# A change to a kernel

A Trainium2 kernel in raw Bass. Each change is traced through the code before it is run; then its result is given, and at the end why.

## The kernel

This version passes the check below. Parts that the changes do not touch are left out, as marked.

~~~python
import math
from contextlib import ExitStack
import numpy as np
import concourse.bass as bass
from concourse import mybir
F32 = mybir.dt.float32
F32R = mybir.dt.float32r
ALU = mybir.AluOpType
ACT = mybir.ActivationFunctionType
AX = mybir.AxisListType
P = 128
D = 512
DC = D // P
BATCH, SEQ = 2, 512
TOK = BATCH * SEQ
TT = TOK // P
QT = SEQ // P
KVH0, G0, HD0 = 8, 4, 128
SCALE0 = float(HD0) ** -0.5
WQ0, WK0, WV0, WO0 = 0, 2048, 2560, 3072
WCOLS = 5120
KVH1, G1, HD1 = 8, 4, 16
SCALE1 = 0.25
# ... lines 24 to 30 stand in the diff
INT0, INT1 = 1792, 1376
NT0 = INT0 // P
NT1 = -(-INT1 // P)
# ... lines 34 to 36 left out
DROPPED = -1.6e38
TAKEN = -3.0e38
EPS = 1e-5
SPLIT_PASSES = ((0, 0), (0, 1), (1, 0))
def build_kernel(nc, x, attn0_w, ffn0_w, mean_w, attn1_w, ffn1_w, ad_rows, quant, consts, rope0, rope1, out):
    ctx = ExitStack()
    with ctx:
        def sem(name):
            return ctx.enter_context(nc.semaphore(name))
        with nc.sbuf_tensor("XT", [P, 8192], F32R) as XT:
            pass
        XT1 = ctx.enter_context(nc.sbuf_tensor("XT1", [P, 4096], F32R))
        SG = ctx.enter_context(nc.sbuf_tensor("SG", [P, 8192], mybir.dt.bfloat16))
        AF = ctx.enter_context(nc.sbuf_tensor("AF", [P, 19300], F32))
        with nc.sbuf_tensor("AR", [P, 25600], F32R) as AR:
            pass
        AR1 = ctx.enter_context(nc.sbuf_tensor("AR1", [P, 10240], F32R))
        BF = ctx.enter_context(nc.sbuf_tensor("BF", [P, 15360], F32))
        PS = ctx.enter_context(nc.psum_tensor("PS", [P, 8, 512], F32))
        scr = nc.dram_tensor("rope_scratch", (BATCH, 5, 2, P, SEQ), F32, kind="Internal").ap()
        def f32(view):
            return view.bitcast(F32)
        y = AF[:, 0:4096].rearrange("p (t d) -> p t d", t=TT)
        ident = AF[:, 4096:4224]
# ... lines 61 to 73 left out
        base = 4608
# ... lines 75 to 106 left out
        hT = AR[:, 6144:10240].rearrange("p (r s k) -> p r s k", r=2, s=2)
        W1 = {"q": AR1[:, 0:4096].rearrange("p (s h c k) -> p s h c k", s=2, h=4, c=DC),
              "k": AR1[:, 4096:5120].rearrange("p (s c k) -> p s c k", s=2, c=DC),
# ... lines 110 to 116 stand in the diff
        S1 = [AF[:, base:base + 8192].rearrange("p (h k) -> p h k", h=16),
# ... lines 118 to 149 stand in the diff
        s_x = sem("s_x")
        s_out = sem("s_out")
        def wait(eng, s, v):
            if isinstance(v, int) and v <= 0:
                return
            eng.wait_ge(s, v)
        def mm3(dst, lhs, rhs, n, flags=True, more=False, first=True):
# ... lines 157 to 166 left out
        def turn_pe(pe, k):
            for t in range(TT):
                pe.wait_ge(T["fed"], TT * k + t + 1)
                wait(pe, T["low"], TT * k + t - 1 if t >= 2 else TT * k)
# ... lines 171 to 173 left out
            pe.wait_ge(T["low"], TT * (k + 1))
        def turn_act(act, k):
            for t in range(TT):
                act.wait_ge(T["turned"], TT * k + t + 1)
                nc.scalar.activation(xT[:, 0, :, t * P:(t + 1) * P],
                                     PS[:, t % 2, :].rearrange("p (c k) -> p c k", c=DC),
                                     ACT.Copy).then_inc(T["high"], 1)
        def turn_dve(dve, k, t):
            dve.wait_ge(T["high"], TT * k + t + 1)
            nc.vector.tensor_tensor(xT[:, 1, :, t * P:(t + 1) * P],
                                    PS[:, t % 2, :].rearrange("p (c k) -> p c k", c=DC),
                                    f32(xT[:, 0, :, t * P:(t + 1) * P]), ALU.subtract).then_inc(T["low"], 1)
        def norm_stats(dve, k, place, t, sem_added, n_added):
            dve.wait_ge(sem_added, n_added)
            nc.vector.bn_stats(stats[:, t, :], y[:, t, :]).then_inc(N["stats"], 1)
            dve.wait_ge(N["stats"], TT * (k - 1) + place + 1)
            nc.vector.bn_aggr(mv[:, t, :], stats[:, t, :]).then_inc(N["aggr"], 1)
        def norm_dve(dve, k, turns=True, meanwhile=lambda: None):
            a, v = TT * (k - 1), 6 * (k - 1)
            dve.wait_ge(N["aggr"], a + TT)
            nc.vector.tensor_scalar(var, mv[:, :, 1], EPS, None, ALU.add).then_inc(N["var"], 1)
# ... lines 195 to 202 left out
            nc.vector.tensor_scalar(nwt, nwt, -0.5, 1.5, ALU.mult, ALU.add).then_inc(N["var"], 1)
# ... lines 204 to 206 left out
            for t in range(TT):
                nc.vector.tensor_scalar(y[:, t, :], y[:, t, :], mv[:, t, 0:1], rstd[:, t:t + 1],
                                        ALU.subtract, ALU.mult).then_inc(T["fed"], 1)
# ... lines 210 to 226 left out
        def w_piece(kind, h, layer1=False):
            if layer1:
                src, dst = w_piece(kind, h)
# ... lines 230 to 237 left out
        def split_hi(act, A, kind, g, h=0):
            src, dst = w_piece(kind, h, A is not A0)
# ... lines 240 to 250 left out
        def split_lo(pool, A, kind, g, h=0):
            src, dst = w_piece(kind, h, A is not A0)
# ... lines 253 to 256 left out
        def upcoming(g, u, last_group):
            b, j = u // QT, (u + 1) % QT
            step = 1 if j > 0 else 2
# ... lines 260 to 311 left out
        def pe_attn0(pe):
            def body(g, first, last_group):
                for u in range(NU):
# ... lines 315 to 320 left out
                    for h in range(G0):
                        dst = PS[:, h // 2, (h % 2) * 256 + lo * P:(h % 2) * 256 + 256]
# ... lines 323 to 378 left out
        def act_attn0(act):
# ... lines 380 to 397 left out
            def mean_abs(g, s):
                act.wait_ge(A0["mean_d"], 6 * g + s + 1)
                wait(act, A0["mean_sum"], 6 * (g - 1) + s + 1 + 1)
                nc.scalar.activation(mch[:, s % 2, 0, :], mch[:, s % 2, 0, :], ACT.Abs,
                                     accum_out=part[:, s:s + 1]).then_inc(A0["mean_abs"], 1)
# ... lines 403 to 417 left out
            def body(g, first, last_group):
                for u in range(NU):
# ... lines 420 to 431 left out
                    for h in range(G0):
                        sl = Sm[:, u % 2, h, k0 * P:256]
                        last = nc.scalar.activation(sl, sl, ACT.Exp, bias=negmax[:, h:h + 1], scale=SCALE0,
                                                    accum_out=rsum[:, h:h + 1])
# ... lines 436 to 455 left out
        def pool_attn0(pool):
# ... lines 457 to 459 left out
            def pnorm(n, i):
# ... lines 461 to 506 left out
        def dve_attn0(dve):
# ... lines 508 to 548 left out
            def body(g, first, last_group):
                for u in range(NU):
# ... lines 551 to 560 left out
                    src = PS[:, 0:2, :].rearrange("p a (h k) -> p (a h) k", h=2)[:, :, k0 * P:256]
# ... lines 562 to 699 left out
        def ffn_sign(act, F, j, s):
            act.wait_ge(F["d"], j + 1)
            nc.scalar.activation(raww[:, s, 0], raww[:, s, 0], ACT.Sign).then_inc(F["sign"], 1)
        def ffn_w13_hi(act, F, j, s):
            act.wait_ge(F["w"], j + 1)
            wait(act, F["gate"], 2 * (j - 1))
            nc.scalar.activation(W13[:, s, 0].rearrange("p m c k -> p (m c k)"), raww[:, s, 0, 0:1024],
                                 ACT.Copy).then_inc(F["w13_hi"], 1)
# ... lines 708 to 714 left out
        def act_ffn(act, F, nt, diff):
# ... lines 716 to 720 left out
            def w2_hi(j, s):
                wait(act, F["down"], TT * (j - 1))
                nc.scalar.activation(W2[:, s, 0], raww[:, s, 0, 1024:1536], ACT.Copy).then_inc(F["w2_hi"], 1)
            def silu(j, b, tile_scale):
                act.wait_ge(F["gate"], 2 * j + b + 1)
                wait(act, F["h"], 2 * (j - 1) + b + 1)
                nc.scalar.activation(sg[:, b], PS[:, 2 * b, :], ACT.Silu, scale=tile_scale).then_inc(F["silu"], 1)
            def h_hi(j, s, b):
                act.wait_ge(F["h"], 2 * j + b + 1)
                wait(act, F["down"], TT * (j - 1))
                nc.scalar.activation(hT[:, s, 0, b * SEQ:(b + 1) * SEQ], hh[:, b], ACT.Copy).then_inc(F["h_hi"], 1)
# ... lines 732 to 746 left out
        def dve_ffn(dve, F, nt, diff, k):
# ... lines 748 to 759 left out
            def yadd(j, t):
                dve.wait_ge(F["down"], TT * j + t + 1)
                nc.vector.tensor_tensor(y[:, t, :], PS[:, 4 + t % 4, :], y[:, t, :], ALU.add).then_inc(F["yadd"], 1)
# ... lines 763 to 777 left out
        def pe_ffn(pe, F, nt):
# ... lines 779 to 792 left out
            def body(j, s, first):
                gate(j, s, 0)
                gate(j, s, 1)
                if not first:
                    down(j - 1, 1 - s)
# ... lines 798 to 805 stand in the diff
        NB = 2 * TT
        TILES1 = [0, 1, 2, 3, 5, 6, 7, 4]
        def tile_of(x):
            n = x // 2
            i = TILES1[n] % QT if x < NB else 0
            return n, i, x % 2, (i + 1) * P
        def before(x):
# ... lines 813 to 818 stand in the diff
            assert NT0 % 2 == 0 and WO0 == 2 * FCOLS
            sp.wait_ge(F0["w2_lo"], NT0 - 1)
            sp.dma_start(raw[:, 0:WO0], attn1_w[:, 0:WO0]).then_inc(A1["raw_qkv"], 16)
            sp.wait_ge(F0["yadd"], TT * NT0)
# ... lines 823 to 829 stand in the diff
                sp.wait_ge(R1["lo"], r + 1)
                for s in range(2):
                    sp.dma_start(scr[b, j, s], f32(rq[:, r % 2, s, :])).then_inc(A1[f"stored{r % 2}"], 16)
# ... lines 833 to 853 stand in the diff
                b, j = r // 5, r % 5
                if j < 4:
# ... lines 856 to 864 left out
                    continue
                pe.wait_ge(A1["wv_lo"], 1)
# ... lines 867 to 885 stand in the diff
                for kb in range(i + 1):
                    tn = tcount(x, q, kb)
                    wait(pe, A1["pt"], tn - 1)
                    for h in range(G1):
# ... lines 890 to 895 left out
            def product(x, q, kb):
                n, i, hf, W = tile_of(x)
                tn = tcount(x, q, kb)
                kv = 4 * hf + q
                pe.wait_ge(A1["pt"], tn + 1)
                if kv == 0 and kb == 0:
                    pe.wait_ge(A1["vz"], n // QT + 1)
# ... lines 903 to 906 left out
            def project(n):
                pe.wait_ge(A1["wo_lo"], 1)
                pe.wait_ge(A1["o_lo"], n + 1)
                wait(pe, A1["yadd"], n)
                mm3(PS[:, 7, :], lambda a, c: OT1[:, a, c, :], lambda m, c: W1["o"][:, m, c, :], G1)\
# ... lines 912 to 917 stand in the diff
                    project((xp - 1) // 2)
                if 0 <= xp < NB and tile_of(xp)[1] > 0:
                    pe.wait_ge(A1["cut"], before(xp) + 1)
                    nc.tensor.matmul(PS[:, 7, 0:1], ones, flag_row, start=True, stop=True)\
# ... lines 922 to 934 left out
        def act_attn1(act):
            split_hi(act, A1, "o", 0)
            def swap(r):
                src = PS[:, 6 + r % 2, :]
# ... lines 939 to 941 left out
                nc.scalar.activation(qs[64:128, r % 2, :], src[0:64, :], ACT.Copy).then_inc(R1["swap"], 1)
            swap(0)
            for r in range(NI):
# ... lines 945 to 948 left out
                nc.scalar.activation(rq[:, r % 2, 0, :], rot, ACT.Copy).then_inc(R1["hi"], 1)
                t = r - 2
                if t < 0:
                    continue
# ... lines 953 to 977 stand in the diff
                n, i, hf, W = tile_of(x)
                act.wait_ge(A1["nmax"], x + 1)
                un = 4 * x + q
                if un >= 2:
                    xx, qq = (x, q - 2) if q >= 2 else (x - 1, q + 2)
                    act.wait_ge(A1["turned"], tcount(xx, qq, tile_of(xx)[1]) + 1)
                for h in range(G1):
                    hd = 4 * q + h
                    kw = {} if i > 0 else {"accum_out": rsum1[:, hd:hd + 1]}
# ... lines 987 to 1010 stand in the diff
                    n = (x - 3) // 2
                    act.wait_ge(A1["pv"], tcount(x - 1, 0, 0))
# ... lines 1013 to 1036 stand in the diff
            for k in ("k", "v", "o"):
                split_lo(pool, A1, k, 0)
            pool.wait_ge(A1["tables"], 16)
# ... lines 1040 to 1042 left out
            def norm(x, q):
                n, i, hf, W = tile_of(x)
                pool.wait_ge(A1["rinv"], 4 * x + q + 1)
# ... lines 1046 to 1068 stand in the diff
            dve.wait_ge(A1["tables"], 16)
            def cos(r):
                dve.wait_ge(R1["swap"], r + 1)
# ... lines 1072 to 1074 left out
            for r in range(NI):
# ... lines 1076 to 1079 left out
                v.tensor_tensor(rot, tcos, qs[:, r % 2, :], ALU.add).then_inc(R1["rot"], 1)
                if r + 1 < NI:
                    cos(r + 1)
                dve.wait_ge(R1["hi"], r + 1)
                v.tensor_tensor(rq[:, r % 2, 1, :], rot, f32(rq[:, r % 2, 0, :]), ALU.subtract)\
# ... lines 1085 to 1095 stand in the diff
                dve.wait_ge(A1["tiny"], tiny[0])
            def evac(x, q):
                n, i, hf, W = tile_of(x)
                if x >= 2:
                    dve.wait_ge(A1["exp"], 4 * (x - 2) + q + 1)
# ... lines 1101 to 1116 stand in the diff
                    return
                N = stat_keys(i)
                dve.wait_ge(A1["stat"], 16 * before(x) + 16)
                me, mo, ve, vo = (stat6[:, :, k] for k in (1, 4, 2, 5))
                step(v.tensor_tensor(st["msum"], me, mo, ALU.add))
# ... lines 1122 to 1130 left out
                step(v.tensor_scalar(st["step"], st["spread"], ztab[:, i - 1:i], None, ALU.mult))
                step(v.tensor_scalar(st["nslope"], st["spread"], ztab[:, 2 + i:3 + i], None, ALU.mult))
                v.scalar_tensor_tensor(st["nthr"][:, x % 2], st["msum"], -0.5, st["step"], ALU.mult, ALU.add)\
                    .then_inc(A1["thr"], 1)
            def update(x, r):
# ... lines 1136 to 1142 stand in the diff
                    step(v.tensor_tensor(st["drop"], before_a, a, ALU.subtract))
                    step(v.tensor_tensor(st["scaled"], st["step"], st["drop"], ALU.mult))
                    step(v.scalar_tensor_tensor(st["scaled"], st["nslope"], PRIOR, st["scaled"], ALU.mult, ALU.add))
                    step(v.tensor_tensor(st["square"], st["drop"], st["drop"], ALU.mult))
                    step(v.tensor_scalar(st["square"], st["square"], PRIOR, None, ALU.add))
                    step(v.reciprocal(st["square"], st["square"]))
                    step(v.tensor_tensor(st["scaled"], st["scaled"], st["square"], ALU.mult))
                    step(v.tensor_scalar(st["err"], a, aim, None, ALU.subtract))
                    step(v.tensor_tensor(st["step"], st["scaled"], st["err"], ALU.mult))
# ... lines 1152 to 1193 stand in the diff
                step(v.tensor_copy(flag_int, PS[0:1, 7, 0:1]))
                good = dve.value_load(flag_int)
# ... lines 1196 to 1202 stand in the diff
                            v.max(best[:, h, 0:8], wk)
                            dve.drain()
                            v.match_replace(wk, best[:, h, 0:8], wk, TAKEN)
# ... lines 1206 to 1212 left out
                v.tensor_copy(flag_row, flag_row).then_inc(A1["tau"], 1)
            def final(x, q):
                n, i, hf, W = tile_of(x)
                dve.wait_ge(A1["exp"], 4 * x + q + 1)
                if i > 0:
                    for h in range(4 * q, 4 * q + 4):
                        pr = P1[:, q % 2, h % 4, 0:W]
                        last = v.scalar_tensor_tensor(pr, S1[x % 2][:, h, 0:W], st["tau"][:, x % 2, h:h + 1], pr,
                                                      ALU.is_ge, ALU.mult, accum_out=rsum1[:, h:h + 1])
                    last.then_inc(A1["final"], 1)
                    dve.wait_ge(A1["final"], 4 * before(x) + q + 1)
                v.reciprocal(rinv1[:, 4 * q:4 * q + 4], rsum1[:, 4 * q:4 * q + 4]).then_inc(A1["rinv"], 1)
            for x in range(-1, NB + 2):
                xp = x - 1
# ... lines 1227 to 1250 stand in the diff
                        dve.wait_ge(A1["pv"], tcount(xp, 0, 0))
                    dve.wait_ge(A1["tiny"], 1)
                    dst = Vz.rearrange("p j (v c) -> p j v c", c=P + HD1)[:, :, :, 0:HD1]
                    src = Vc[:, b * QT:(b + 1) * QT, :].rearrange("p j (v c) -> p j v c", c=HD1)
                    v.tensor_copy(dst, src).then_inc(A1["vz"], 1)
                if topk:
                    resolve(xp)
                elif 0 <= xp < NB:
                    v.memset(st["tau"][:, xp % 2], 0.0).then_inc(A1["tau"], 1)
                for q in range(4):
                    if 0 <= xp < NB:
# ... lines 1262 to 1267 stand in the diff
        block = ctx.enter_context(nc.Block())
        @block.sync
        def _(sp):
            for t in range(TT):
                sp.dma_start(y[:, t, :], x[t * P:(t + 1) * P, :]).then_inc(s_x, 16)
            sp.dma_start(ident, consts[:, 0:128]).then_inc(s_const, 16)
            sp.dma_start(mask0, consts[:, 128:384]).then_inc(s_const, 16)
            sp.dma_start(AF[:, base + WCOLS:base + WCOLS + 1024], rope0).then_inc(s_const, 16)
            sp_attn0(sp)
            def free0(sp, slot):
                assert 2 * FCOLS <= WCOLS
                if slot == 0:
                    for k, count in (("q", G0), ("k", 1), ("v", 1), ("o", 1)):
                        sp.wait_ge(A0[f"w{k}_lo"], count * KVH0)
# ... lines 1282 to 1354 left out
def _constants():
    i = np.arange(P)
    ident = np.eye(P, dtype=np.float32)
# ... lines 1358 to 1365 stand in the diff
        return np.concatenate([np.cos(ang), np.sin(ang) * sign], axis=1).astype(np.float32)
    half0 = HD0 // 2
    f0 = (np.float32(10000.0) ** (-np.arange(half0, dtype=np.float32) / np.float32(half0))).astype(np.float32)
    f1 = (np.float32(1.0) / np.float32(10000.0) ** (np.arange(0, HD1, 2, dtype=np.float32) / np.float32(HD1)))
# ... lines 1370 to 1377 left out
    return 0.5 * (lo + hi)
def _quantiles():
# ... lines 1380 to 1387 stand in the diff
def _layout(i):
    wq, wk, wv = (_chunks(np.asarray(i[k])) for k in ("L0_attn_wq", "L0_attn_wk", "L0_attn_wv"))
    wo = np.asarray(i["L0_attn_wo"]).reshape(KVH0, G0, P, D).transpose(0, 2, 1, 3).reshape(KVH0, P, G0 * D)
# ... lines 1391 to 1397 left out
        return np.concatenate([g, u, w2.T.reshape(nt, P, D)], axis=2)
# ... lines 1399 to 1415 left out
    rows = np.broadcast_to(a("L1_ffn_ad")[None, :], (P, D))
    consts, rope0, rope1 = _constants()
# ... lines 1418 to 1432 left out
~~~

## The check

Each version is built for the chip and then run in the instruction-level simulator with its race detector on. The run must end, and the outputs must be finite and agree with the reference within bounds. A version can fail by a data race, a semaphore race, a deadlock, NaN or inf, wrong values, a read of memory that it has not written, or a refusal by the build. The simulator fills memory that was never written with NaN and refuses most reads of bytes that still belong to an earlier tile.

## Change 1, to the kernel above

~~~diff
--- before.py
+++ after.py
@@ -24,7 +24,10 @@
 TOPK = 128
 RESOLVED = P * 16
 WINDOW = 15
-AIM = TOPK - (WINDOW + 1) // 2
+SIDE = (WINDOW + 1) // 2
+AIM = TOPK
+BIG = 2.0 ** 126
+NONE = 99.0
 ROUNDS = 4
 PRIOR = 8.0
 ACC_OF = (0, 1, 0, 2)
@@ -110,7 +113,9 @@
               "v": AR1[:, 5120:6144].rearrange("p (s c k) -> p s c k", s=2, c=DC),
               "o": AR1[:, 6144:10240].rearrange("p (s h k) -> p s h k", s=2, h=4)}
         qst = XT1.rearrange("p (r h k) -> p r h k", r=2, h=16)
-        sgn = SG.rearrange("p (h k) -> p h k", h=16)
+        above = SG[:, 0:1536].rearrange("p (r k) -> p r k", r=3)
+        causal_big = SG[:, 1536:2048]
+        ident_b, big_b, negbig_b = SG[:, 2048:2176], SG[:, 2176:2304], SG[:, 2304:2432]
         kst = AR1[:, 0:4096].rearrange("p (h k) -> p h k", h=KVH1)
         OT1 = AR1[:, 4096:5120].rearrange("p (s h k) -> p s h k", s=2, h=4)
         ident_r, mask_r = AR1[:, 5120:5248], AR1[:, 5248:5376]
@@ -118,32 +123,34 @@
               BF[:, 0:8192].rearrange("p (h k) -> p h k", h=16)]
         rq = BF[:, 0:2048].bitcast(F32R).rearrange("p (r s k) -> p r s k", r=2, s=2)
         Vz = BF[:, 8192:12800].rearrange("p (j k) -> p j k", j=QT)
-        X1 = BF[:, 12800:13824].rearrange("p (r k) -> p r k", r=2)
+        work = BF[:, 12800:13312]
         o = base + 8192
         P1 = AF[:, o:o + 4096].rearrange("p (r h k) -> p r h k", r=2, h=4)
         PT1 = AF[:, o + 4096:o + 5120].rearrange("p (r k) -> p r k", r=2)
         Vc = AF[:, o + 5120:o + 6144].rearrange("p (t k) -> p t k", t=TT)
         assert o + 6144 <= 19300
-        X_even, X_odd = X1[:, 0], [X1[:, 1], AF[:, o + 5120:o + 5632]]
+        bigs = AF[:, base + WCOLS + 1280:base + WCOLS + 1920]
         small = BF[:, 13824:15360]
         names16 = ("nslope", "step", "drop", "scaled", "square", "err", "spread", "msum", "mdiff", "vsum")
         st = {n: small[:, 16 * k:16 * k + 16] for k, n in enumerate(names16)}
         o = 16 * len(names16)
         acc = small[:, o:o + 48].rearrange("p (r h) -> p r h", r=3)
         o += 48
+        st["thr"] = small[:, o:o + 16]
+        o += 16
         for n in ("nthr", "rmax", "nmax", "tau"):
             st[n] = small[:, o:o + 32].rearrange("p (r h) -> p r h", r=2)
             o += 32
         stat6 = small[:, o:o + 96].rearrange("p (h s) -> p h s", h=16)
         ztab = small[:, o + 96:o + 102]
-        iota16 = small[:, o + 104:o + 120]
-        best = small[:, o + 128:o + 384].rearrange("p (h s) -> p h s", h=16)
-        hit = small[:, o + 384:o + 640].rearrange("p (h s) -> p h s", h=16)[:, :, 0:WINDOW]
-        val = small[:, o + 640:o + 896].rearrange("p (h s) -> p h s", h=16)[:, :, 0:WINDOW]
-        flag_row = small[:, o + 896:o + 897]
-        flag_int = small[0:1, o + 897:o + 898].bitcast(mybir.dt.int32)
-        assert o + 898 <= 1280
-        junk = [AF[:, base + 14336:base + 14592].bitcast(mybir.dt.bfloat16), small[:, 1280:1536].bitcast(mybir.dt.bfloat16)]
+        at_tau, at_gap = small[:, o + 102:o + 118], small[:, o + 118:o + 134]
+        flag_row = small[:, o + 134:o + 135]
+        flag_int = small[0:1, o + 135:o + 136].bitcast(mybir.dt.int32)
+        o += 136
+        best, hit, val, gap = (small[:, o + 256 * k:o + 256 * k + 256].rearrange("p (h s) -> p h s", h=16) for k in range(4))
+        o += 1024
+        assert o <= 1536
+        junk = [AF[:, base + 14336:base + 14592].bitcast(mybir.dt.bfloat16), BF[:, 13312:13568].bitcast(mybir.dt.bfloat16)]
         rsum1, rinv1 = AF[:, 4528:4544], AF[:, 4544:4560]
         s_const = sem("s_const")
         s_ready = sem("s_ready")
@@ -798,8 +805,8 @@
             tiles(pe, nt, body)
             down(nt - 1, (nt - 1) % 2)
         A1 = names("a1", "raw_qkv", "raw_wo", "wq_hi", "wq_lo", "wk_hi", "wk_lo", "wv_hi", "wv_lo", "wo_hi", "wo_lo",
-                   "tables", "vproj", "v", "vz", "stored0", "stored1", "kst", "qst0", "qst1", "mask", "mask_r",
-                   "scores", "evac", "tiny", "stat", "nmax", "thr", "acc", "cut", "below", "below_odd", "pick", "tau",
+                   "tables", "vproj", "v", "vz", "stored0", "stored1", "kst0", "kst1", "qst0", "qst1", "mask", "mask_r",
+                   "ring_full", "ring_free", "kneg", "above", "tiny", "stat", "nmax", "thr", "acc", "cut", "tau",
                    "flag_ps", "exp", "final", "rinv", "pnorm", "turned", "pt", "pv", "o_hi", "o_lo", "yproj", "yadd")
         R1 = names("r1", "proj", "swap", "cos", "sin", "rot", "hi", "lo")
         NI = 5 * BATCH
@@ -813,6 +820,12 @@
             return sum(1 for v in range(x) if tile_of(v)[1] > 0)
         def stat_keys(i):
             return P * min(i, 2)
+        def scored(x, h):
+            return 16 * x + 32 * before(x - 1) + h
+        def listed(x, h, side):
+            return 16 * min(x + 2, NB) + 32 * before(x) + 2 * h + side
+        def keys_read(x):
+            return (listed(x, 15, 1) if tile_of(x)[1] > 0 else scored(x, 15)) + 1
         def tcount(x, q, kb):
             return sum(4 * (tile_of(v)[1] + 1) for v in range(x)) + q * (tile_of(x)[1] + 1) + kb
         def sp_attn1(sp):
@@ -823,7 +836,9 @@
             sp.dma_start(raw[:, WO0:WCOLS], attn1_w[:, WO0:WCOLS]).then_inc(A1["raw_wo"], 16)
             sp.dma_start(AF[:, rope1_at:rope1_at + 1024], rope1).then_inc(A1["tables"], 16)
             sp.dma_start(ztab, quant[:, 0:6]).then_inc(A1["mask"], 16)
-            sp.dma_start(iota16, quant[:, 8:24]).then_inc(A1["mask"], 16)
+            sp.dma_start(at_tau, quant[:, 8:24]).then_inc(A1["mask"], 16)
+            sp.dma_start(at_gap, quant[:, 24:40]).then_inc(A1["mask"], 16)
+            sp.dma_start(bigs, consts[:, 896:1536]).then_inc(A1["mask"], 16)
             sp.dma_start(mask0[:, 0:P], consts[:, 768:896]).then_inc(A1["mask"], 16)
             for r in range(NI):
                 b, j = r // 5, r % 5
@@ -833,21 +848,22 @@
             sp.wait_ge(A1["v"], TT)
             for s in range(2):
                 sp.wait_ge(A1[f"stored{s}"], 16 * NI)
-            for n in range(TT):
-                b, i = n // QT, tile_of(2 * n)[1]
+            for x in range(NB):
+                n, i, hf, W = tile_of(x)
+                b = n // QT
+                if x >= 2:
+                    sp.wait_ge(A1["ring_full"], keys_read(x - 2))
                 if n % QT == 0:
-                    if b > 0:
-                        sp.wait_ge(A1["scores"], QT * 32)
-                    for a, s in enumerate((0, 1, 0)):
-                        src = scr[b, 4, s].rearrange("(c h) t -> c h t", c=HD1)
-                        sp.dma_start(f32(kst[a * HD1:(a + 1) * HD1]), src).then_inc(A1["kst"], 16)
-                for x in (2 * n, 2 * n + 1):
-                    if x >= 2:
-                        sp.wait_ge(A1["scores"], 16 * (x - 1))
+                    for low in (0, 64):
+                        for a, s in enumerate((0, 1, 0)):
+                            src = scr[b, 4, s].rearrange("(c h) t -> c h t", c=HD1)
+                            sp.dma_start(f32(kst[low + a * HD1:low + (a + 1) * HD1, 4 * hf:4 * hf + 4]),
+                                         src[:, 4 * hf:4 * hf + 4]).then_inc(A1[f"kst{hf}"], 16)
+                for low in (0, 64):
                     for j in range(2):
                         for a, s in enumerate((0, 0, 1)):
-                            src = scr[b, 2 * (x % 2) + j, s].rearrange("(c h) t -> c h t", c=HD1)
-                            sp.dma_start(f32(qst[a * HD1:(a + 1) * HD1, x % 2, 8 * j:8 * j + 8]),
+                            src = scr[b, 2 * hf + j, s].rearrange("(c h) t -> c h t", c=HD1)
+                            sp.dma_start(f32(qst[low + a * HD1:low + (a + 1) * HD1, x % 2, 8 * j:8 * j + 8]),
                                          src[:, :, i * P:(i + 1) * P]).then_inc(A1[f"qst{x % 2}"], 16)
         def pe_attn1(pe):
             for r in range(NI):
@@ -867,19 +883,35 @@
                 wait(pe, A1["v"], t - 1)
                 mm3(PS[:, 4 + t % 2, 0:P], lambda a, c: xT[:, a, c, t * P:(t + 1) * P],
                     lambda m, c: W1["v"][:, m, c, :], DC).then_inc(A1["vproj"], 1)
-            pe.wait_ge(A1["mask_r"], 2)
+            pe.wait_ge(A1["mask_r"], 6)
+            def slot(k):
+                wait(pe, A1["ring_free"], k - 3)
+                return PS[:, k % 4]
             def scores(x, q):
                 n, i, hf, W = tile_of(x)
                 if q == 0:
-                    pe.wait_ge(A1["kst"], 48 * (n // QT + 1))
-                    pe.wait_ge(A1[f"qst{x % 2}"], 16 * 6 * (x // 2 + 1))
-                for h in range(G1):
-                    head = hf * 16 + 4 * q + h
-                    wait(pe, A1["evac"], 16 * x + 4 * q + h - 3)
-                    nc.tensor.matmul(PS[:, h, 0:W], qst[0:48, x % 2, 4 * q + h, :], kst[0:48, head // G1, 0:W],
+                    pe.wait_ge(A1[f"kst{hf}"], 96 * (n // QT + 1))
+                    pe.wait_ge(A1[f"qst{x % 2}"], 16 * 12 * (x // 2 + 1))
+                for h in range(4 * q, 4 * q + 4):
+                    dst = slot(scored(x, h))
+                    nc.tensor.matmul(dst[:, 0:W], qst[0:48, x % 2, h, :], kst[0:48, 4 * hf + h // G1, 0:W],
                                      start=True, stop=False)
-                    nc.tensor.matmul(PS[:, h, W - P:W], ident_r, mask_r, start=False, stop=True)\
-                        .then_inc(A1["scores"], 1)
+                    nc.tensor.matmul(dst[:, W - P:W], ident_r, mask_r, start=False, stop=True)\
+                        .then_inc(A1["ring_full"], 1)
+            def lists(x, h):
+                n, i, hf, W = tile_of(x)
+                q, k = qst[:, x % 2, h, :], kst[:, 4 * hf + h // G1, 0:W]
+                mark = above[:, h % 3, 0:W]
+                pe.wait_ge(A1["above"], 16 * before(x) + h + 1)
+                dst = slot(listed(x, h, 0))
+                nc.tensor.matmul(dst[:, 0:W], ident_b, causal_big[:, SEQ - W:SEQ], start=True, stop=False)
+                nc.tensor.matmul(dst[:, 0:W], negbig_b, mark, start=False, stop=False)
+                nc.tensor.matmul(dst[:, 0:W], q[0:48], k[0:48], start=False, stop=True).then_inc(A1["ring_full"], 1)
+                if h % 8 == 0:
+                    pe.wait_ge(A1["kneg"], 2 * (n // QT) + hf + 1)
+                dst = slot(listed(x, h, 1))
+                nc.tensor.matmul(dst[:, 0:W], big_b, mark, start=True, stop=False)
+                nc.tensor.matmul(dst[:, 0:W], q[64:112], k[64:112], start=False, stop=True).then_inc(A1["ring_full"], 1)
             def values(x, q):
                 n, i, hf, W = tile_of(x)
                 pe.wait_ge(A1["pnorm"], 4 * x + q + 1)
@@ -912,6 +944,9 @@
                     .then_inc(A1["yproj"], 1)
             for x in range(-1, NB + 2):
                 xp = x - 1
+                if 0 <= xp < NB and tile_of(xp)[1] > 0:
+                    for h in range(16):
+                        lists(xp, h)
                 if x + 1 < NB:
                     scores(x + 1, 0)
                 if xp >= 1 and (xp - 1) % 2:
@@ -953,25 +988,20 @@
                 act.wait_ge(A1["vproj"], t + 1)
                 nc.scalar.activation(Vc[:, t, :], PS[:, 4 + t % 2, 0:P], ACT.Copy).then_inc(A1["v"], 1)
             act.wait_ge(A1["vproj"], TT)
-            act.wait_ge(A1["mask"], 48)
+            act.wait_ge(A1["mask"], 80)
             nc.scalar.activation(ident_r, ident, ACT.Copy).then_inc(A1["mask_r"], 1)
             nc.scalar.activation(mask_r, mask0[:, 0:P], ACT.Copy).then_inc(A1["mask_r"], 1)
-            def count(x, r, heads=range(16)):
+            nc.scalar.activation(ident_b, ident, ACT.Copy).then_inc(A1["mask_r"], 1)
+            nc.scalar.activation(causal_big, bigs[:, 0:SEQ], ACT.Copy).then_inc(A1["mask_r"], 1)
+            nc.scalar.activation(big_b, bigs[:, SEQ:SEQ + P], ACT.Copy).then_inc(A1["mask_r"], 1)
+            nc.scalar.activation(negbig_b, bigs[:, SEQ:SEQ + P], ACT.Copy, scale=-1.0).then_inc(A1["mask_r"], 1)
+            def count(x, r):
                 n, i, hf, W = tile_of(x)
                 act.wait_ge(A1["thr"], ROUNDS * before(x) + r + 1)
-                first = 16 * (ROUNDS * before(x) + r)
-                for h in heads:
-                    if r < ROUNDS - 1:
-                        wait(act, A1["acc"], first + h - 1)
-                        place = junk[h % 2]
-                    else:
-                        k = 8 * (before(x) - 1) + h // 2
-                        if h % 2 == 0:
-                            wait(act, A1["below"], k + 1)
-                        else:
-                            wait(act, A1["below_odd"], 2 * k + 1)
-                        place = sgn[:, h, :]
-                    nc.scalar.activation(place[:, 0:W], S1[x % 2][:, h, 0:W], ACT.Sign,
+                first = 16 * ((ROUNDS - 1) * before(x) + r)
+                for h in range(16):
+                    wait(act, A1["acc"], first + h - 1)
+                    nc.scalar.activation(junk[h % 2][:, 0:W], S1[x % 2][:, h, 0:W], ACT.Sign,
                                          bias=st["nthr"][:, x % 2, h:h + 1],
                                          accum_out=acc[:, ACC_OF[r], h:h + 1]).then_inc(A1["acc"], 1)
             def exp(x, q):
@@ -987,24 +1017,15 @@
                     last = nc.scalar.activation(P1[:, q % 2, h, 0:W], S1[x % 2][:, hd, 0:W], ACT.Exp,
                                                 bias=st["nmax"][:, x % 2, hd:hd + 1], scale=SCALE1, **kw)
                 last.then_inc(A1["exp"], 1)
-            def pt(x, q, between=lambda: None):
+            def pt(x, q):
                 for kb in range(tile_of(x)[1] + 1):
-                    if kb > 0:
-                        between()
                     tn = tcount(x, q, kb)
                     act.wait_ge(A1["turned"], tn + 1)
                     wait(act, A1["pv"], tn - 1)
                     nc.scalar.activation(PT1[:, tn % 2, :], PS[:, 4 + tn % 2, :], ACT.Copy).then_inc(A1["pt"], 1)
             for x in range(0, NB + 2):
                 xp = x - 1
-                search = x < NB and tile_of(x)[1] > 0
-                counted = 0
-                def last_round(heads=1):
-                    nonlocal counted
-                    if search:
-                        upto = min(counted + heads, 16)
-                        count(x, ROUNDS - 1, range(counted, upto))
-                        counted = upto
+                search, shown = x < NB and tile_of(x)[1] > 0, 0 <= xp < NB
                 if search:
                     count(x, 0)
                 if x >= 3 and x % 2:
@@ -1013,24 +1034,22 @@
                     wait(act, A1["yproj"], n)
                     nc.scalar.activation(OT1[:, 0], PS[:, 6, :].rearrange("p (h k) -> p h k", h=4), ACT.Copy)\
                         .then_inc(A1["o_hi"], 1)
+                if shown:
+                    exp(xp, 0)
                 if search:
-                    for r in range(1, ROUNDS - 1):
-                        count(x, r)
-                if 0 <= xp < NB:
-                    exp(xp, 0)
+                    count(x, 1)
+                if shown:
                     exp(xp, 1)
-                    last_round(6)
+                if search:
+                    count(x, 2)
+                if shown:
                     act.wait_ge(A1["tau"], xp + 1)
-                    pt(xp, 0, last_round)
+                    pt(xp, 0)
                     exp(xp, 2)
-                    last_round()
-                    pt(xp, 1, last_round)
+                    pt(xp, 1)
                     exp(xp, 3)
-                    last_round()
-                    pt(xp, 2, last_round)
-                    last_round(2)
-                    pt(xp, 3, last_round)
-                last_round(16)
+                    pt(xp, 2)
+                    pt(xp, 3)
         def pool_attn1(pool):
             for h in range(4):
                 split_lo(pool, A1, "q", 0, h)
@@ -1046,23 +1065,19 @@
                 sl = P1[:, q % 2, :, 0:W]
                 nc.gpsimd.tensor_tensor(sl, sl, rinv1[:, 4 * q:4 * q + 4].unsqueeze(2).to_broadcast([P, G1, W]),
                                         ALU.mult).then_inc(A1["pnorm"], 1)
-            def below(x, pair):
-                n, i, hf, W = tile_of(x)
-                h, k = 2 * pair + 1, 8 * before(x) + pair
-                dst = X_odd[pair % 2][:, 0:W]
-                pool.wait_ge(A1["vz"], 1)
-                wait(pool, A1["pick"], 6 * (k - 1))
-                pool.wait_ge(A1["acc"], 16 * (ROUNDS * before(x) + ROUNDS - 1) + h + 1)
-                nc.gpsimd.tensor_scalar(dst, sgn[:, h, 0:W], 0.0, DROPPED, ALU.max, ALU.mult)\
-                    .then_inc(A1["below_odd"], 1)
-                pool.wait_ge(A1["below_odd"], 2 * k + 1)
-                nc.gpsimd.tensor_tensor(dst, dst, S1[x % 2][:, h, 0:W], ALU.add).then_inc(A1["below_odd"], 1)
+            def negate(b, hf):
+                k = kst[64:112, 4 * hf:4 * hf + 4]
+                pool.wait_ge(A1[f"kst{hf}"], 96 * (b + 1))
+                nc.gpsimd.tensor_scalar(k, f32(k), -1.0, None, ALU.mult).then_inc(A1["kneg"], 1)
+                pool.wait_ge(A1["kneg"], 2 * b + hf + 1)
+            negate(0, 0)
+            negate(0, 1)
             for x in range(NB):
-                if tile_of(x)[1] > 0:
-                    for pair in range(8):
-                        below(x, pair)
                 for q in range(4):
                     norm(x, q)
+                if x in (2 * QT - 2, 2 * QT - 1):
+                    pool.wait_ge(A1["pnorm"], 4 * x + 4)
+                    negate(1, x % 2)
         def dve_attn1(dve):
             v = nc.vector
             nc.vector.memset(Vz, 0.0).then_inc(A1["tiny"], 1)
@@ -1085,11 +1100,12 @@
                     .then_inc(R1["lo"], 1)
             dve.wait_ge(A1["v"], TT)
             dve.wait_ge(A1["wo_lo"], 1)
-            dve.wait_ge(A1["mask"], 48)
-            dve.wait_ge(A1["mask_r"], 2)
+            dve.wait_ge(A1["mask"], 80)
+            dve.wait_ge(A1["mask_r"], 6)
             for s in range(2):
                 dve.wait_ge(A1[f"stored{s}"], 16 * NI)
-            tiny = [1]
+            v.memset(gap, 1.0).then_inc(A1["tiny"], 1)
+            tiny = [2]
             def step(ins):
                 ins.then_inc(A1["tiny"], 1)
                 tiny[0] += 1
@@ -1101,16 +1117,17 @@
                     if tile_of(x - 2)[1] > 0:
                         dve.wait_ge(A1["final"], 4 * before(x - 2) + q + 1)
                 for h in range(4 * q, 4 * q + 4):
-                    dve.wait_ge(A1["scores"], 16 * x + h + 1)
-                    v.tensor_scalar(S1[x % 2][:, h, 0:W], PS[:, h % 4, 0:W], 0.0, TAKEN, ALU.add, ALU.max,
-                                    accum_out=st["rmax"][:, x % 2, h:h + 1]).then_inc(A1["evac"], 1)
+                    k = scored(x, h)
+                    dve.wait_ge(A1["ring_full"], k + 1)
+                    v.tensor_scalar(S1[x % 2][:, h, 0:W], PS[:, k % 4, 0:W], 0.0, TAKEN, ALU.add, ALU.max,
+                                    accum_out=st["rmax"][:, x % 2, h:h + 1]).then_inc(A1["ring_free"], 1)
                 if i > 0:
                     for h in range(4 * q, 4 * q + 4):
-                        dve.wait_ge(A1["evac"], 16 * x + h + 1)
+                        dve.wait_ge(A1["ring_free"], scored(x, h) + 1)
                         v.bn_stats(stat6[:, h, :], S1[x % 2][:, h, 0:stat_keys(i)]).then_inc(A1["stat"], 1)
             def start(x):
                 n, i, hf, W = tile_of(x)
-                dve.wait_ge(A1["evac"], 16 * x + 16)
+                dve.wait_ge(A1["ring_free"], scored(x, 15) + 1)
                 v.tensor_scalar(st["nmax"][:, x % 2], st["rmax"][:, x % 2], -SCALE1, None, ALU.mult)\
                     .then_inc(A1["nmax"], 1)
                 if i == 0:
@@ -1136,7 +1153,7 @@
                 n, i, hf, W = tile_of(x)
                 aim = 2.0 * AIM - W
                 a, before_a, t = acc[:, ACC_OF[r]], acc[:, ACC_OF[r - 1]], st["nthr"][:, x % 2]
-                dve.wait_ge(A1["acc"], 16 * (ROUNDS * before(x) + r + 1))
+                dve.wait_ge(A1["acc"], 16 * ((ROUNDS - 1) * before(x) + r + 1))
                 if r < 2:
                     step(v.scalar_tensor_tensor(st["step"], a, aim, st["nslope"], ALU.subtract, ALU.mult))
                 else:
@@ -1152,42 +1169,38 @@
                     step(v.tensor_tensor(st["err"], st["err"], st["err"], ALU.mult))
                     step(v.scalar_tensor_tensor(st["step"], st["err"], (WINDOW - 1.0) ** 2 + 1, st["step"],
                                                 ALU.is_gt, ALU.mult))
-                v.tensor_tensor(t, t, st["step"], ALU.add).then_inc(A1["thr"], 1)
-            def pick(x, pair):
+                if r < 2:
+                    v.tensor_tensor(t, t, st["step"], ALU.add).then_inc(A1["thr"], 1)
+                else:
+                    v.scalar_tensor_tensor(st["thr"], t, -1.0, st["step"], ALU.mult, ALU.subtract).then_inc(A1["thr"], 1)
+            def mark(x, h):
                 n, i, hf, W = tile_of(x)
-                even, odd = X_even[:, 0:W], X_odd[pair % 2][:, 0:W]
-                h, k = 2 * pair, 8 * before(x) + pair
-                wait(dve, A1["pick"], 6 * k - 1)
-                dve.wait_ge(A1["acc"], 16 * (ROUNDS * before(x) + ROUNDS - 1) + h + 1)
-                v.scalar_tensor_tensor(even, sgn[:, h, 0:W], DROPPED, S1[x % 2][:, h, 0:W],
-                                       ALU.mult, ALU.min).then_inc(A1["below"], 1)
-                dve.wait_ge(A1["below"], k + 1)
-                v.max(best[:, h, 0:8], even).then_inc(A1["pick"], 1)
-                dve.wait_ge(A1["below_odd"], 2 * k + 2)
-                v.max(best[:, h + 1, 0:8], odd).then_inc(A1["pick"], 1)
-                dve.wait_ge(A1["pick"], 6 * k + 1)
-                v.match_replace(even, best[:, h, 0:8], even, TAKEN).then_inc(A1["pick"], 1)
-                dve.wait_ge(A1["pick"], 6 * k + 2)
-                v.match_replace(odd, best[:, h + 1, 0:8], odd, TAKEN).then_inc(A1["pick"], 1)
-                dve.wait_ge(A1["pick"], 6 * k + 3)
-                v.max(best[:, h, 8:16], even).then_inc(A1["pick"], 1)
-                dve.wait_ge(A1["pick"], 6 * k + 4)
-                v.max(best[:, h + 1, 8:16], odd).then_inc(A1["pick"], 1)
+                if h == 0:
+                    dve.wait_ge(A1["thr"], ROUNDS * (before(x) + 1))
+                v.tensor_scalar(above[:, h % 3, 0:W], S1[x % 2][:, h, 0:W], st["thr"][:, h:h + 1], -1.0,
+                                ALU.is_ge, ALU.add, accum_out=acc[:, 2, h:h + 1]).then_inc(A1["above"], 1)
+            def pick(x, h):
+                W = tile_of(x)[3]
+                for side in range(2):
+                    k = listed(x, h, side)
+                    dve.wait_ge(A1["ring_full"], k + 1)
+                    v.max(best[:, h, SIDE * side:SIDE * side + SIDE], PS[:, k % 4, 0:W]).then_inc(A1["ring_free"], 1)
             def cut(x):
                 n, i, hf, W = tile_of(x)
-                missing, after = rsum1, rsum1
-                wait(dve, A1["pnorm"], 4 * x)
-                dve.wait_ge(A1["acc"], 16 * ROUNDS * (before(x) + 1))
-                step(v.tensor_scalar(missing, acc[:, ACC_OF[3]], -0.5, TOPK - W / 2.0, ALU.mult, ALU.add))
-                step(v.tensor_tensor(hit, iota16.unsqueeze(1).to_broadcast([P, 16, 16])[:, :, 0:WINDOW],
-                                     missing.unsqueeze(2).to_broadcast([P, 16, 16])[:, :, 0:WINDOW], ALU.is_equal))
-                dve.wait_ge(A1["pick"], 6 * (8 * before(x) + 8))
-                step(v.tensor_tensor(val, hit, best[:, :, 0:WINDOW], ALU.mult))
-                step(v.tensor_reduce(st["tau"][:, x % 2], val, AX.X, ALU.add))
-                step(v.tensor_tensor(val, hit, best[:, :, 1:WINDOW + 1], ALU.mult))
-                step(v.tensor_reduce(after, val, AX.X, ALU.add))
-                step(v.tensor_tensor(after, after, st["tau"][:, x % 2], ALU.is_lt))
-                v.tensor_reduce(flag_row, after, AX.X, ALU.add).then_inc(A1["cut"], 1)
+                missing, below, over = st["square"], st["err"], st["scaled"]
+                rows = missing.unsqueeze(2).to_broadcast([P, 16, 16])
+                dve.wait_ge(A1["above"], 16 * (before(x) + 1))
+                step(v.tensor_scalar(missing, acc[:, 2], -1.0, float(TOPK - W), ALU.mult, ALU.add))
+                step(v.tensor_tensor(hit, at_tau.unsqueeze(1).to_broadcast([P, 16, 16]), rows, ALU.is_equal))
+                dve.wait_ge(A1["ring_free"], listed(x, 15, 1) + 1)
+                step(v.tensor_tensor(val, hit, best, ALU.mult))
+                step(v.tensor_reduce(below, val[:, :, 0:SIDE], AX.X, ALU.add))
+                step(v.tensor_reduce(over, val[:, :, SIDE:2 * SIDE], AX.X, ALU.add))
+                step(v.tensor_tensor(st["tau"][:, x % 2], below, over, ALU.subtract))
+                step(v.tensor_tensor(gap[:, :, 0:WINDOW], best[:, :, 0:WINDOW], best[:, :, 1:WINDOW + 1], ALU.is_gt))
+                step(v.tensor_tensor(hit, at_gap.unsqueeze(1).to_broadcast([P, 16, 16]), rows, ALU.is_equal))
+                step(v.tensor_tensor(val, hit, gap, ALU.mult))
+                v.tensor_reduce(flag_row, val.rearrange("p h s -> p (h s)"), AX.X, ALU.add).then_inc(A1["cut"], 1)
             def resolve(x):
                 n, i, hf, W = tile_of(x)
                 dve.wait_ge(A1["flag_ps"], before(x) + 1)
@@ -1196,7 +1209,7 @@
                 with dve.If(good != RESOLVED):
                     dve.wait_ge(A1["exp"], 4 * x + 2)
                     for h in range(16):
-                        row, wk = S1[x % 2][:, h, 0:W], X_even[:, 0:W]
+                        row, wk = S1[x % 2][:, h, 0:W], work[:, 0:W]
                         v.tensor_copy(wk, row)
                         dve.drain()
                         with dve.Fori(0, TOPK // 8):
@@ -1227,24 +1240,27 @@
                 topk = 0 <= xp < NB and tile_of(xp)[1] > 0
                 done = (x - 3) // 2 if x >= 3 and x % 2 else -1
                 search = 0 <= x < NB and tile_of(x)[1] > 0
-                for pair in range(8):
+                if topk:
+                    mark(xp, 0)
+                    mark(xp, 1)
+                for h in range(16):
                     if topk:
-                        pick(xp, pair)
-                    if search and pair in (2, 5):
-                        update(x, (pair - 2) // 3)
-                    if done >= 0 and pair == 3:
+                        if h + 2 < 16:
+                            mark(xp, h + 2)
+                        pick(xp, h)
+                    if search and h in (6, 14):
+                        update(x, (h - 6) // 8)
+                    if done >= 0 and h == 7:
                         dve.wait_ge(A1["o_hi"], done + 1)
                         v.tensor_tensor(OT1[:, 1], PS[:, 6, :].rearrange("p (h k) -> p h k", h=4), f32(OT1[:, 0]),
                                         ALU.subtract).then_inc(A1["o_lo"], 1)
-                    if done >= 0 and pair == 7:
+                    if done >= 0 and h == 15:
                         dve.wait_ge(A1["yproj"], done + 1)
                         t = TILES1[done]
                         v.tensor_tensor(y[:, t, :], PS[:, 7, :], y[:, t, :], ALU.add).then_inc(A1["yadd"], 1)
                         norm_stats(dve, 3, done, t, A1["yadd"], done + 1)
                 if topk:
                     cut(xp)
-                if search:
-                    update(x, 2)
                 if 0 <= xp < NB and xp % (2 * QT) == 0:
                     b = xp // (2 * QT)
                     if b > 0:
@@ -1262,6 +1278,8 @@
                         final(xp, q)
                     if x + 1 < NB:
                         evac(x + 1, q)
+                    if search and q == 2:
+                        update(x, 2)
                 if x + 1 < NB:
                     start(x + 1)
         CONST_DMAS = 3
@@ -1358,8 +1376,10 @@
     neg = np.float32(NEG)
     prev = np.where(i[None, :] > i[:, None], np.float32(0), neg)
     diag = np.where(i[None, :] <= i[:, None], np.float32(0), neg)
+    causal = np.concatenate([np.zeros((P, 384), np.float32), diag], axis=1)
     consts = np.concatenate([ident, prev, diag, np.zeros((P, 384), np.float32),
-                             np.maximum(diag, np.float32(DROPPED))], axis=1).astype(np.float32)
+                             np.maximum(diag, np.float32(DROPPED)),
+                             np.where(causal < 0, -2 * BIG, -BIG), BIG * ident], axis=1).astype(np.float32)
     def table(inv_freq, freq_of_row):
         ang = np.arange(SEQ, dtype=np.float32)[None, :] * inv_freq[freq_of_row][:, None]
         sign = np.where(np.arange(P) < 64, np.float32(-1), np.float32(1))[:, None]
@@ -1380,8 +1400,11 @@
     q = np.arange(P)[:, None] + P * np.arange(1, QT)[None, :] + 1.0
     z = np.vectorize(_normal_quantile)(1.0 - AIM / q)
     slope = 0.25 * np.sqrt(2 * np.pi) * np.exp(z * z / 2) / q
-    one_to_16 = np.broadcast_to(np.arange(1.0, 17.0), (P, 16))
-    return np.concatenate([-0.5 * z, -slope, np.zeros((P, 2)), one_to_16], axis=1).astype(np.float32)
+    j = np.arange(SIDE)
+    at_tau = np.concatenate([np.where(j < SIDE - 1, j + 1, NONE), -j])
+    at_gap = np.concatenate([np.where(j < SIDE - 1, j + 1, NONE), np.where(j < SIDE - 1, -1 - j, 0)])
+    where = np.broadcast_to(np.concatenate([at_tau, at_gap]), (P, 4 * SIDE))
+    return np.concatenate([-0.5 * z, -slope, np.zeros((P, 2)), where], axis=1).astype(np.float32)
 def _chunks(w):
     n = w.shape[1] // P
     return w.reshape(DC, P, n, P).transpose(2, 1, 0, 3)
~~~

### Trace

1. Hunks in order.
- Constants: `SIDE`=8, `AIM`=128, `BIG`, `NONE`.
- `SG`: `sgn` becomes `above` (3 slots), `causal_big`, `ident_b`, `big_b`, `negbig_b`.
- `work`, `bigs`, `st["thr"]`, `at_tau`, `at_gap` and `gap` are new. `junk[1]` moves.
- Semaphores: `kst0/1`, `ring_full`, `ring_free`, `kneg`, `above`.
- Counters `scored`, `listed`, `keys_read`.
- SP: five `mask` DMAs. k and q are also loaded at partitions 64..111.
- PE: `slot` ring on banks 0..3, new `lists`.
- ACT: six constant copies, three counting rounds, `exp` interleaved.
- Pool: `below` is removed, `negate` is added.
- DVE: `gap` memset, `mark`, new `pick` and `cut`; `update(x, 2)` moves.
- Host: `consts` grows, quantile tables change.

2. Space. `small`: 160+48+16+128=352, +136=488, +1024=1512 ≤ 1536. `work` 12800:13312 and `junk[1]` 13312:13568 stay below 13824. `bigs` is base+6400:base+7040, inside `S1[0]`. It is loaded after `F0["yadd"]` and read by ACT copies behind `mask` 80 (5×16). The first `evac` write into `S1[0]` follows `dve.wait_ge(A1["mask_r"], 6)`. `consts` has 896+512+128=1536 columns, and `quant` has 40. The declared input shapes lie in lines left out.

3. Ring numbering. Tiles by x: i = 0,0,1,1,2,2,3,3,1,1,2,2,3,3,0,0. PE issues scores(0..3) as 0..63, and `scored(3,0)`=48+32·before(2)=48. At loop x=3, `lists(2)` starts at `listed(2,0,0)`=64 and ends at 95. `scored(4,0)`=64+32·before(3)=96. `listed(3,0,0)`=80+32=112, and `scored(5,0)`=80+64=144. At the end, `scored(15,15)`=255+32·12=639 with before(14)=12. `listed(13,0,0)`=240+32·11=592..623, and `scored(15,0)`=624. The numbers are contiguous in PE issue order. DVE frees in the same order, since pick(xp) precedes evac(x+1). `slot(k)` waits `ring_free` ≥ k−3, which means item k−4 on the same bank was read. Only DVE reads banks 0..3 here.

4. Slots of `above`. `mark(h+2)` overwrites the slot read by `lists(h−1)`. DVE issued `pick(h−1)` earlier, and it waited `ring_full` ≥ `listed(h−1,1)`+1, the matmul group that read that slot last. Across x, all sixteen picks precede `mark(xp+1,0)`. For progress, `lists(h)` needs mark h, issued before pick(h−2), so no cycle forms.

5. Key reload. At x=8 SP waits `keys_read(6)`=`listed(6,15,1)`+1, the last reader of the hf=0 half, and at x=9 `keys_read(7)` for hf=1. Each half counts 6×16=96, and each q load 12×16. Both match the PE waits. Could one `qst` semaphore mix two loads? Load x+2 is issued only behind `keys_read(x)`, after `scores(x)` passed its wait, so no second load is in flight.

6. `negate`. It rewrites `kst[64:112]` in place after `kst{hf}` ≥ 96(b+1). `scores` reads 0:48 only. `lists` waits `kneg` ≥ 2b+hf+1 before side 1 at h=0, and the increments arrive in the order (0,0),(0,1),(1,0),(1,1), each waited on by Pool. Progress: `negate(1,0)` follows norm(6), which needs final(6) in DVE loop 7. The reload needs `lists(6)` in PE loop 7. Its user `lists(8)` is in PE loop 9. `negate(1,1)` follows norm(7) and needs `lists(7)` in PE loop 8, which needs only `kneg` 2. No cycle. Whether Pool may write float32r the Trainium skill does not say; the printed `split_lo(pool, ...)` takes a destination from `w_piece`, whose body is left out.

7. `thr` and `acc` counts. Per searched tile `thr` gets start, update 0, update 1 and update 2, which is 4=`ROUNDS`. `mark` waits 4·(before+1). `acc` gets 48 per tile, matching `(ROUNDS - 1)`. `mark` writes `acc[:, 2]`, which ACT no longer touches because `ACC_OF[0..2]` is 0,1,0. `st["thr"]` is rewritten by update(x,2) after `cut(xp)` waited on `above`. The scratch `square`, `err`, `scaled` shared by `cut` and `update` passes through `step` waits.

8. ACT against DVE in loop x. count(x,1) needs update(x,0) at h=6, which needs count(x,0). count(x,2) needs update(x,1) at h=14. ACT then waits `tau`, produced by `resolve`, which needs `exp` ≥ 4xp+2, already issued before count(x,2). update(x,2) at q=2 needs count(x,2), issued before `exp(xp,2)`. final(xp,2) needs exp(xp,2), behind pt(xp,0), which needs final(xp,0) and norm. All point backwards. `o_hi` precedes exp(xp,0), and the flag matmul on bank 7 waits `cut`, which follows the `yadd` at h=15.

9. Removed wait `wait(dve, A1["pnorm"], 4 * x)` guarded `rsum1` as scratch, and `cut` no longer writes `rsum1`. Does the earlier exp(xp,0) race on `rsum1` when i=0? For xp=14, q=0 it writes heads 0..3 after `turned` for (13,2), which follows `rinv` (13,2) and so reciprocal (13,0). Ordered.

10. PSUM group with two row tiles. Side 1 is `big_b` over rows 0..127, then `q[64:112]`, `k[64:112]` with 48 rows starting at 64, into the same bank with no semaphore between. The Trainium skill, "PSUM — Partial Sum Buffer", states the collision for different row tiles of one tiling mode. Here the first matmul occupies all rows, including 64..111, so the two share row groups and are not disjoint tiles. The side 0 `q[0:48]` matmul goes to another bank, k%4 apart. `start=True` opens each group and covers 0:W on all partitions.

11. Values. `mark` has `ALU.is_ge, ALU.add, accum_out`. In the printed `evac`, op1 (`ALU.max`, scalar `TAKEN`) serves as the reduction. With an accumulator reading, `above` holds 0/1 and the sum is count−1. With an elementwise reading it holds 0/−1 and the sum is count−W. `missing = -acc + (TOPK - W)` gives 128−count only for the second. The matmuls fit the second as well: side 0 gives −BIG + (−BIG)(−1) + s = s below the threshold, and side 1 gives BIG·(−1) − s there, −s above. Under the 0/1 reading, `missing` would miss every `at_gap` entry for large W, the flag would differ from `RESOLVED`, and the exact fallback on `work` would set tau. Which form runs the Trainium skill does not say.

12. Overflow. The causal entry is −2·BIG=−2^127. A masked key is below the threshold, so under 0/−1 it becomes −2^126, plus s. Under 0/1 a masked key adds 0, and an unmasked key above gives −2^127. Both are finite in fp32 and bf16. The order −BIG, +BIG, s cancels exactly before s is added. `val = hit*best` stays finite. For missing=m in 1..7, tau is the m-th below and gap index m−1 is checked. For missing=0, index 15 reads the memset 1.0 and tau=−best[8], the smallest above. For missing=−1, tau=−best[9] with gap index 8. This selects 128 keys.

13. Weighing. Counts, ring order and waits all close, and no fault is certain. The riskiest new access is PE reading `kst[64:112]` after DMA reload and Pool negation, closed by `pe.wait_ge(A1["kneg"], 2 * (n // QT) + hf + 1)` with the reload behind `keys_read(x - 2)`. Residual risk lies in build rules for the partition-64 float32r matmul and the mixed-row group. The forecast is a pass.

Verdict before the run: it passes the check (chance of passing: 62 in 100).

### Result

The version passed the check. It also gave the right result on a Trainium2 chip.

## Why change 1 passed

A near version failed with a data race:

~~~text
RaceCondition: Serialization hazard (Pool instruction with Q7 core 0 reading SBUF partitions 64-79 then Pool instruction with Q7 core 4 reading SBUF partitions 64-79): the earlier instruction is Pool instruction #392 and engine Pool is only synchronized with Pool instructions through #389 when the current instruction issues; two Q7 cores both reading, or both writing, the same 16 SBUF partitions at the same time can corrupt data and hang the Pool engine (seen on trn2 hardware). Make the Pool engine wait for the earlier instruction's completion before it issues the current one.
Earlier instruction:
[cut]
~~~

From that version to this one:

~~~diff
--- before.py
+++ after.py
@@ -1070,4 +1070,5 @@
                 pool.wait_ge(A1[f"kst{hf}"], 96 * (b + 1))
                 nc.gpsimd.tensor_scalar(k, f32(k), -1.0, None, ALU.mult).then_inc(A1["kneg"], 1)
+                pool.wait_ge(A1["kneg"], 2 * b + hf + 1)
             negate(0, 0)
             negate(0, 1)
@@ -1076,4 +1077,5 @@
                     norm(x, q)
                 if x in (2 * QT - 2, 2 * QT - 1):
+                    pool.wait_ge(A1["pnorm"], 4 * x + 4)
                     negate(1, x % 2)
         def dve_attn1(dve):
~~~

The weakest place is `negate`, which puts a new Pool instruction on partitions 64..111 between Pool instructions that cover all 128 partitions. The Trainium skill, "GPSIMD Engine Reference", states that consecutive Pool instructions are no barrier between Q7 cores. The rule that decides the case comes from the message and is stricter: two Q7 cores both reading, or both writing, the same 16 partitions at once count as a hazard, with no data dependence needed. The page warns only of a read after another core's write; the message has core 0 reading partitions 64-79, likely in the instruction on `kst[64:112, ...]`.

The near version lacks both waits of hunks 1 and 2. In the message the earlier instruction reads with core 0 and the later with core 4. The pair is likely a `negate` and a following `norm`; the instruction text is cut. On trn2 this has been seen to corrupt data and hang the engine, as the message says; the near version was not run on a chip. `pool.wait_ge(A1["kneg"], 2 * b + hf + 1)` closes it: values 1, 2, 3, 4 hold Pool until each `negate` completes. `pool.wait_ge(A1["pnorm"], 4 * x + 4)`, 28 at x=6 and 32 at x=7, closes the reverse order, `norm` then `negate`; that wait removed alone was not run. The chip run of this version gave the right result.

The trace in hindsight. The forecast was right, but the trace missed the real risk. Step 6 noted "each waited on by Pool" only to fix the order of `kneg` increments. It never tested `negate` against its Pool neighbours and never cited the `pnorm` wait. Step 13 ranked PE's read of `kst[64:112]` as riskiest.



Steps 2 and 6 rested on left-out lines; steps 10 and 11 left open questions. The result settles that the build accepts the float32r Pool write and the partition-64 matmul. It does not show which `mark` form runs, since the fallback also gives right values.

To carry over. When a change adds a Pool instruction on a partition range that does not start at 0, check that wherever it and another Pool instruction would have different Q7 cores both reading, or both writing, the same 16 partitions, Pool issues the later one only behind the earlier one's completion, by a wait (direct or through other engines) or an explicit drain, even where the two touch different bytes.
